# A change to a kernel

A Trainium2 kernel in raw Bass. Each change is traced through the code before it is run; then its result is given, and at the end why.

## The inputs

From the reference program:

~~~python
kernel_name = 'mk_conv_seq_d2_conv_nchw512_r4_6c5825'
~~~

The reference program's inputs, by name, type and shape:

~~~text
x: float32 [32, 128, 32, 32]
L0_conv_gn_w: float32 [128]
L0_conv_gn_b: float32 [128]
L0_conv_qkv_w: float32 [384, 128]
L0_conv_qkv_b: float32 [384]
L0_conv_proj_w: float32 [128, 128]
L0_conv_proj_b: float32 [128]
L1_conv_Wq: float32 [16, 128]
L1_conv_bq: float32 [16]
L1_conv_Wk: float32 [16, 128]
L1_conv_bk: float32 [16]
L1_conv_Wv: float32 [128, 128]
L1_conv_bv: float32 [128]
L1_conv_gamma: float32 [1]
~~~

## The kernel

This version passes the check below. Parts that the changes do not touch are left out, as marked.

~~~python
from contextlib import ExitStack
import concourse.bass as bass
from concourse import mybir
F32 = mybir.dt.float32
F16 = mybir.dt.float16
ALU = mybir.AluOpType
ACT = mybir.ActivationFunctionType
AX = mybir.AxisListType
IMAGES = 32
C = 128
N = 1024
HALF = 512
TILES = N // C
PER_HALF = TILES // 2
CQK = C // 8
GROUP = C // 32
EPS = 1e-5
W_UP = 64.0
P_UP = 4096.0
STACK = 96
BN = 6
class Image:
# ... lines 23 to 25 left out
    def before(self, d):
        q = self.p - d
        return Image(self.pair + q // 2, q % 2)
    def exists(self):
        return not isinstance(self.n, int) or 0 <= self.n < IMAGES
def every_iteration(engine, body):
    for it in range(3):
        body(Image(it // 2, it % 2))
    with engine.Fori(1, IMAGES // 2 - 1) as pair:
        body(Image(pair, 1))
        body(Image(pair + 1, 0))
    for it in range(IMAGES - 1, IMAGES + 3):
        body(Image(it // 2, it % 2))
def build(nc, x, gn_w, gn_b, qkv_w, qkv_b, proj_w, proj_b, Wq, bq, Wk, bk, Wv, bv, gamma, out):
    ctx = ExitStack()
    with ctx:
        def sb(name, shape, dt=F32):
            return ctx.enter_context(nc.sbuf_tensor(name, shape, dt))
        def sem(name):
            return ctx.enter_context(nc.semaphore(name))
# ... lines 46 to 52 left out
        w_head = sb("w_head", [C, 3, C], F16)
        w_tail = sb("w_tail", [C, 3, C], F16)
        w1_qk = sb("w1_qk", [2 * CQK, C])
        w1_qk_t = sb("w1_qk_t", [C, 2, C])
        w1_v = sb("w1_v", [C, C])
        w1_v_t = sb("w1_v_t", [C, C])
        gnw = sb("gnw", [C, 1])
# ... lines 60 to 62 left out
        b_v = sb("b_v", [C, 1])
        b_proj = sb("b_proj", [C, 1])
        bias0 = sb("bias0", [C, 1])
        b1_q = sb("b1_q", [C, 1])
        b1_k = sb("b1_k", [C, 1])
        b1_v = sb("b1_v", [C, 1])
        gam = sb("gam", [C, 1])
        gam_down = sb("gam_down", [C, 1])
# ... lines 71 to 83 left out
        v_head = sb("v_head", [C, TILES, C], F16)
        v_tail = sb("v_tail", [C, TILES, C], F16)
        x1 = sb("x1", [C, 2, N])
        qk1_32 = sb("qk1_32", [C, 2, 2, HALF])
        qk1 = sb("qk1", [C, 2, 2, N], F16)
        v1_head = sb("v1_head", [C, TILES, C], F16)
        v1_tail = sb("v1_tail", [C, TILES, C], F16)
# ... lines 91 to 97 left out
        scores = [ctx.enter_context(nc.psum_tensor(f"scores{l}", [C, N], F32)) for l in range(2)]
        turned = [ctx.enter_context(nc.psum_tensor(f"turned{l}", [C, HALF], F32)) for l in range(2)]
        side = [ctx.enter_context(nc.psum_tensor(f"side{l}", [C, HALF], F32)) for l in range(2)]
        setup_loaded = sem("setup_loaded")
        waited = sem("waited")
        waited_dve = sem("waited_dve")
        zeroed = sem("zeroed")
        consts_made = sem("consts_made")
        setup_pe = sem("setup_pe")
        setup_dve = sem("setup_dve")
# ... lines 108 to 117 left out
        qk_out = sem("qk_out")
        qk_headed = sem("qk_headed")
        qk_tailed = sem("qk_tailed")
# ... lines 121 to 123 left out
        qk1_made = sem("qk1_made")
        qk1_out = sem("qk1_out")
        qk1_headed = sem("qk1_headed")
        qk1_tailed = sem("qk1_tailed")
# ... lines 128 to 142 left out
        attended = [sem(f"attended{l}") for l in range(2)]
        block = ctx.enter_context(nc.Block())
        GN_STEPS = 10
        SETUP_DVE_ALL = 14
        QK_PLACES = ((5, 0), (5, 1), (6, 0), (7, 0))
        QK_BANK = (1, 1, 1, 0)
        N_LOADS = 21
        K_SIDE, Q_SIDE = 1, 0
        def tile_of(layer, it, k):
            if layer == 0:
                return it, k
            return (it.before(2), k + 4) if k < 4 else (it.before(1), k - 4)
        def previous_tile(layer, it, k):
            return tile_of(layer, it.before(1), 7) if k == 0 else tile_of(layer, it, k - 1)
        def skip(im):
            return not im.exists()
        @block.sync
        def _(sp):
            col = lambda v: v.rearrange("(p a) -> p a", a=1)
            loads = [(w_qkv[:, j, :], qkv_w[j * C:(j + 1) * C, :]) for j in range(3)]
            loads += [(w_proj[:, :], proj_w), (w1_v[:, :], Wv), (w1_qk[0:CQK, :], Wq),
                      (w1_qk[CQK:2 * CQK, :], Wk), (gnw[:, :], col(gn_w)), (gnb[:, :], col(gn_b)),
                      (b_q[:, :], col(qkv_b[0:C])), (b_k[:, :], col(qkv_b[C:2 * C])),
                      (b_v[:, :], col(qkv_b[2 * C:3 * C])), (b_proj[:, :], col(proj_b)),
                      (b1_v[:, :], col(bv)), (gam[:, :], col(gamma).partition_broadcast(C))]
            sp.dma_start(x_raw[:, :], x_img[0]).then_inc(x_loaded[0], 16)
            for dst, src in loads:
                sp.dma_start(dst, src).then_inc(setup_loaded, 16)
            sp.wait_ge(zeroed, 2)
            for r in range(0, STACK, 32):
                sp.dma_start(b1_q[r:r + CQK, :], col(bq)).then_inc(setup_loaded, 16)
                sp.dma_start(b1_k[r:r + CQK, :], col(bk)).then_inc(setup_loaded, 16)
            def load_x(im):
                sp.wait_ge(x_biased, im.n)
                sp.wait_ge(h32_done, im.n)
                sp.wait_ge(h_head_done, im.n)
                sp.dma_start(x_raw[:, :], x_img[im.n]).then_inc(x_loaded[im.p], 16)
            def body(it):
                nxt, second, first = it.before(-1), it.before(3), it.before(2)
                if not skip(nxt):
                    load_x(nxt)
                if not skip(second):
                    sp.wait_ge(y_done, second.n * 2 + 2)
                    sp.dma_start(out_img[second.n, :, HALF:N], y[:, 1, :]).then_inc(y_stored[1], 16)
                if not skip(first):
                    sp.wait_ge(y_done, first.n * 2 + 1)
                    sp.dma_start(out_img[first.n, :, 0:HALF], y[:, 0, :]).then_inc(y_stored[0], 16)
            every_iteration(sp, body)
            for h in range(2):
                sp.wait_ge(y_stored[h], 16 * IMAGES)
        @block.gpsimd
        def _(pool):
            nc.gpsimd.memset(b1_q[:, :], 0.0).then_inc(zeroed, 1)
            nc.gpsimd.memset(b1_k[:, :], 0.0).then_inc(zeroed, 1)
            nc.gpsimd.memset(w1_qk_t[:, :, :], 0.0).then_inc(consts_made, 1)
            nc.gpsimd.memset(ident[:, :], 0.0).then_inc(consts_made, 1)
            nc.gpsimd.memset(group_mean[:, :], 1.0 / GROUP).then_inc(consts_made, 1)
            pool.wait_ge(consts_made, 3)
            nc.gpsimd.affine_select(out=ident[:, :], in_=ident[:, :], compare_op=ALU.not_equal, fill=1.0,
                                    base=0, pattern=[[-1, C]], channel_multiplier=1).then_inc(consts_made, 1)
            gm = group_mean[:, :].rearrange("p (g e) -> p g e", e=GROUP)
            nc.gpsimd.affine_select(out=gm, in_=gm, compare_op=ALU.is_ge, fill=0.0, base=0,
# ... lines 205 to 211 left out
            def stand_apart():
                pool.sem_inc(waited, 1)
            def normalise(layer, it, k):
                im, t = tile_of(layer, it, k)
                if skip(im):
                    return
                pool.wait_ge(inverted[layer], im.n * TILES + t + 1)
                stand_apart()
                nc.gpsimd.tensor_scalar(prob[layer][:, t % 2, :], prob[layer][:, t % 2, :],
                                        rinv[layer][:, t:t + 1], P_UP, ALU.mult,
                                        ALU.mult).then_inc(normed[layer], 1)
# ... lines 223 to 233 left out
            def h_tail_out(im):
                pool.wait_ge(h_head_done, im.n + 1)
                pool.wait_ge(h32_done, im.n + 1)
                nc.gpsimd.tensor_tensor(h_tail[:, im.p, :], h32[:, :], h_head[:, im.p, :],
                                        ALU.subtract).then_inc(h_tail_done, 1)
            def y_out(im, h):
                cols = slice(h * HALF, (h + 1) * HALF)
                pool.wait_ge(y_scaled, im.n * 2 + h + 1)
                pool.wait_ge(x1_biased, im.n + 1)
                nc.gpsimd.tensor_tensor(y[:, h, :], y[:, h, :], x1[:, im.p, cols],
                                        ALU.add).then_inc(y_done, 1)
            def qk1_head_out(im, j):
                s, h = (K_SIDE, Q_SIDE)[j % 2], j // 2
                pool.wait_ge(qk1_out, im.n * 4 + j + 1)
                stand_apart()
                nc.gpsimd.tensor_scalar(qk1[0:STACK, im.p, s, h * HALF:(h + 1) * HALF],
                                        qk1_32[0:STACK, s, h, :], 1.0, 0.0, ALU.mult,
                                        ALU.add).then_inc(qk1_headed, 1)
            def x_bias(im):
                pool.wait_ge(x_loaded[im.p], im.pair * 16 + 16)
                stand_apart()
                if isinstance(im.n, int) and im.n == 0:
                    pool.wait_ge(setup_dve, SETUP_DVE_ALL)
                if not (isinstance(im.n, int) and im.n < 2):
                    pool.wait_ge(x1_done, im.n * 2 - 2)
                    stand_apart()
                nc.gpsimd.tensor_scalar(xb[:, im.p, :], x_raw[:, :], bias0[:, 0:1], 1.0, ALU.add,
                                        ALU.mult).then_inc(x_biased, 1)
            def qk_split(im, j):
                s, h = (K_SIDE, K_SIDE, Q_SIDE, Q_SIDE)[j], j % 2
                pool.wait_ge(qk_out, im.n * 4 + j + 1)
                stand_apart()
                nc.gpsimd.tensor_scalar(qk_head[:, im.p, s, h * HALF:(h + 1) * HALF], qk32[:, s, h, :],
                                        1.0, 0.0, ALU.mult, ALU.add).then_inc(qk_headed, 1)
                pool.wait_ge(qk_headed, im.n * 4 + j + 1)
                nc.gpsimd.tensor_tensor(qk_tail[:, im.p, s, h * HALF:(h + 1) * HALF], qk32[:, s, h, :],
                                        qk_head[:, im.p, s, h * HALF:(h + 1) * HALF],
                                        ALU.subtract).then_inc(qk_tailed, 1)
            def body(it):
                nxt, l0, l1 = it.before(-1), it.before(1), it.before(2)
                for k in range(8):
                    if k in (1, 4) and not skip(l0):
                        qk1_head_out(l0, 1 if k == 1 else 3)
                    if k == 4 and not skip(nxt):
                        h_tail_out(nxt)
                    if k == 6 and not skip(nxt):
                        qk_split(nxt, 1)
                    normalise(0, it, k)
                    if k in (0, 3) and not skip(l0):
                        qk1_head_out(l0, 0 if k == 0 else 2)
                    if k in (5, 6, 7) and not skip(nxt):
                        qk_split(nxt, (0, 2, 3)[k - 5])
                    normalise(1, it, k)
                    if k == 0 and not skip(it.before(3)):
                        y_out(it.before(3), 1)
                    if k == 2 and not skip(l1):
                        pool.wait_ge(v1_made, l1.n * 2 + 2)
                        stand_apart()
                        nc.gpsimd.tensor_scalar(x1[:, l1.p, :], x1[:, l1.p, :], gam_bv[:, 0:1], 1.0,
                                                ALU.add, ALU.mult).then_inc(x1_biased, 1)
                    if k == 2 and not skip(nxt):
                        gn_rsqrt(nxt)
                    if k == 3 and not skip(nxt):
                        h_full(nxt)
                        x_bias(nxt)
                    if k == 4 and not skip(l1):
                        y_out(l1, 0)
# ... lines 301 to 309 left out
        def _(act):
            def exponent(layer, it, k):
                im, t = tile_of(layer, it, k)
                if skip(im):
                    return
                act.wait_ge(maxed[layer], im.n * TILES + t + 1)
                if not (isinstance(im.n, int) and im.n * TILES + t < 2):
                    act.wait_ge(transposed[layer], (im.n * TILES + t - 1) * 2)
                nc.scalar.activation(prob[layer][:, t % 2, :], scores[layer][:, :], ACT.Exp,
                                     bias=nmax[layer][:, t:t + 1], scale=1.0,
                                     accum_out=rsum[layer][:, t:t + 1]).then_inc(exped[layer], 1)
            def pt_head_out(layer, it, k, h):
                im, t = previous_tile(layer, it, k)
                if skip(im):
                    return
                act.wait_ge(transposed[layer], im.n * 16 + t * 2 + h + 1)
                at = (t % PER_HALF) * C
                nc.scalar.activation(
                    pt_head[layer][:, t // PER_HALF, PER_HALF * h:PER_HALF * (h + 1), at:at + C],
                    turned[layer][:, :].rearrange("p (j n) -> p j n", n=C), ACT.Copy
                ).then_inc(pt_headed[layer], 1)
            def qk_copy_out(im, j):
                s, h = (K_SIDE, K_SIDE, Q_SIDE, Q_SIDE)[j], j % 2
                act.wait_ge(qk_made, im.n * 4 + j + 1)
                if not (isinstance(im.n, int) and im.n == 0):
                    act.wait_ge(qk_tailed, im.n * 4 + j - 3)
                elif j == 0:
                    act.wait_ge(setup_dve, SETUP_DVE_ALL)
                src = side[QK_BANK[j]][:, :]
                bias, scale = (b_q, C ** -0.5 / W_UP) if s == Q_SIDE else (b_k, 1.0 / W_UP)
                nc.scalar.activation(qk32[:, s, h, :], src, ACT.Identity, bias=bias[:, 0:1],
                                     scale=scale).then_inc(qk_out, 1)
            def qk1_copy_out(im, j):
                s, h = (K_SIDE, Q_SIDE)[j % 2], j // 2
                act.wait_ge(qk1_made, im.n * 4 + j + 1)
                if not (isinstance(im.n, int) and im.n == 0):
                    act.wait_ge(qk1_tailed, im.n * 4 + j - 3)
                bias = b1_k if s == K_SIDE else b1_q
                nc.scalar.activation(qk1_32[:, s, h, :], side[0][:, :], ACT.Identity,
                                     bias=bias[:, 0:1], scale=1.0).then_inc(qk1_out, 1)
            def h_head_out(im):
                act.wait_ge(gn_dve, im.n * GN_STEPS + GN_STEPS)
                if not (isinstance(im.n, int) and im.n < 2):
                    act.wait_ge(v_made, im.n * 2 - 2)
                nc.scalar.activation(h_head[:, im.p, :], x_raw[:, :], ACT.Identity, bias=gs[:, 5:6],
                                     scale=gs[:, 4:5]).then_inc(h_head_done, 1)
            def y_scale(im, h):
                act.wait_ge(attended[1], im.n * 2 + h + 1)
                if not (isinstance(im.n, int) and im.n == 0):
                    act.wait_ge(y_stored[h], im.n * 16)
                nc.scalar.activation(y[:, h, :], side[1][:, :], ACT.Copy,
                                     scale=gam_down[:, 0:1]).then_inc(y_scaled, 1)
            def v_head_out(im, h):
                act.wait_ge(v_made, im.n * 2 + h + 1)
                nc.scalar.activation(v_head[:, PER_HALF * h:PER_HALF * (h + 1), :],
                                     side[0][:, :].rearrange("p (t c) -> p t c", c=C), ACT.Copy,
                                     scale=1.0 / W_UP).then_inc(v_headed, 1)
            def v1_head_out(im, h):
                act.wait_ge(v1_made, im.n * 2 + h + 1)
                nc.scalar.activation(v1_head[:, PER_HALF * h:PER_HALF * (h + 1), :],
                                     side[1][:, :].rearrange("p (t c) -> p t c", c=C),
                                     ACT.Copy).then_inc(v1_headed, 1)
            def extra(it, k, place):
                nxt, l0, l1 = it.before(-1), it.before(1), it.before(2)
                if k in (0, 3) and not skip(l0):
                    qk1_copy_out(l0, (0 if k == 0 else 2) + place)
                if k == 1 and not skip(l1):
                    v1_head_out(l1, place)
                if k == 4 and not skip(it):
                    v_head_out(it, place)
                if (k, place) in QK_PLACES and not skip(nxt):
                    qk_copy_out(nxt, QK_PLACES.index((k, place)))
            def body(it):
                for k in range(8):
                    pt_head_out(0, it, k, 0)
                    pt_head_out(1, it, k, 0)
                    exponent(0, it, k)
                    extra(it, k, 0)
                    pt_head_out(0, it, k, 1)
                    exponent(1, it, k)
                    pt_head_out(1, it, k, 1)
                    extra(it, k, 1)
                    if k == 0 and not skip(it.before(3)):
                        y_scale(it.before(3), 1)
                    if k == 3 and not skip(it.before(-1)):
                        h_head_out(it.before(-1))
                    if k == 4 and not skip(it.before(2)):
                        y_scale(it.before(2), 0)
# ... lines 398 to 403 left out
        def _(dve):
# ... lines 405 to 411 left out
            def invert(layer, it, k):
                im, t = tile_of(layer, it, k)
                if skip(im):
                    return
                dve.wait_ge(exped[layer], im.n * TILES + t + 1)
                nc.vector.reciprocal(rinv[layer][:, t:t + 1],
                                     rsum[layer][:, t:t + 1]).then_inc(inverted[layer], 1)
            def pt_tail_out(layer, it, k, h):
                im, t = previous_tile(layer, it, k)
                if skip(im):
                    return
                dve.wait_ge(pt_headed[layer], im.n * 16 + t * 2 + h + 1)
                at = (t % PER_HALF) * C
                part = (slice(None), t // PER_HALF, slice(PER_HALF * h, PER_HALF * (h + 1)),
                        slice(at, at + C))
                nc.vector.tensor_tensor(pt_tail[layer][part],
                                        turned[layer][:, :].rearrange("p (j n) -> p j n", n=C),
                                        pt_head[layer][part], ALU.subtract).then_inc(pt_tailed[layer], 1)
            def gn_first(im, h):
                s = im.n * GN_STEPS
                if h == 0:
                    dve.wait_ge(x_loaded[im.p], im.pair * 16 + 16)
                    if not (isinstance(im.n, int) and im.n == 0):
                        dve.wait_ge(h32_done, im.n)
                        dve.wait_ge(h_head_done, im.n)
                nc.vector.bn_stats(stats[:, h, :], x_raw[:, h * HALF:(h + 1) * HALF]).then_inc(gn_dve, 1)
                if h == 1:
                    dve.wait_ge(gn_dve, s + 2)
                    dve.sem_inc(waited_dve, 1)
                    nc.vector.bn_aggr(mv[:, :], stats[:, :, :]).then_inc(gn_dve, 1)
# ... lines 442 to 455 left out
            def gn_third(im):
                dve.wait_ge(gn_pe, im.n * 2 + 2)
                nc.vector.tensor_scalar(gs[:, 6:7], side[1][:, 1:2], EPS, 1.0, ALU.add,
                                        ALU.mult).then_inc(gn_dve, 1)
# ... lines 460 to 468 left out
                    dve.wait_ge(gn_dve, s + 9)
                    op = nc.vector.tensor_tensor(gs[:, 5:6], gnb[:, 0:1], gs[:, 7:8], ALU.subtract)
                op.then_inc(gn_dve, 1)
            def qk1_split(im, j):
                s, h = (K_SIDE, Q_SIDE)[j % 2], j // 2
                r = 32 if s == K_SIDE else 64
                cols = slice(h * HALF, (h + 1) * HALF)
                dve.wait_ge(qk1_headed, im.n * 4 + j + 1)
                nc.vector.tensor_tensor(qk1[r:r + 32, im.p, s, cols], qk1_32[r:r + 32, s, h, :],
                                        qk1[r:r + 32, im.p, s, cols], ALU.subtract).then_inc(qk1_tailed, 1)
            def v_tail_out(im, h):
                dve.wait_ge(v_headed, im.n * 2 + h + 1)
                part = (slice(None), slice(PER_HALF * h, PER_HALF * (h + 1)), slice(None))
                nc.vector.scalar_tensor_tensor(out=v_tail[part],
                                               in0=side[0][:, :].rearrange("p (t c) -> p t c", c=C),
                                               scalar=1.0 / W_UP, in1=v_head[part], op0=ALU.mult,
                                               op1=ALU.subtract).then_inc(v_tailed, 1)
            def v1_tail_out(im, h):
                dve.wait_ge(v1_headed, im.n * 2 + h + 1)
                part = (slice(None), slice(PER_HALF * h, PER_HALF * (h + 1)), slice(None))
                nc.vector.tensor_tensor(v1_tail[part], side[1][:, :].rearrange("p (t c) -> p t c", c=C),
                                        v1_head[part], ALU.subtract).then_inc(v1_tailed, 1)
            def x1_out(im, h):
                cols = slice(h * HALF, (h + 1) * HALF)
                dve.wait_ge(attended[0], im.n * 2 + h + 1)
                dve.wait_ge(x_biased, im.n + 1)
                if not (isinstance(im.n, int) and im.n < 2):
                    dve.wait_ge(y_done, (im.n - 2) * 2 + h + 1)
                nc.vector.scalar_tensor_tensor(out=x1[:, im.p, cols], in0=side[0][:, :], scalar=1.0 / P_UP,
                                               in1=xb[:, im.p, cols], op0=ALU.mult,
                                               op1=ALU.add).then_inc(x1_done, 1)
# ... lines 500 to 515 left out
            dve.wait_ge(setup_pe, 3)
            nc.vector.tensor_copy(w_vproj_t[:, :], scores[0][:, 2 * C:3 * C]).then_inc(setup_dve, 1)
            dve.wait_ge(setup_pe, 4)
            nc.vector.tensor_copy(w1_v_t[:, :], scores[0][:, 3 * C:4 * C]).then_inc(setup_dve, 1)
            dve.wait_ge(setup_pe, 5)
            dve.wait_ge(consts_made, 1)
            for s in range(2):
                src = scores[1][:, s * CQK:(s + 1) * CQK].rearrange("p (a c) -> p a c", a=1)
                dst = w1_qk_t[:, s, 0:STACK].rearrange("p (a c) -> p a c", c=32)[:, :, 0:CQK]
                nc.vector.tensor_copy(dst, src.to_broadcast([C, 3, CQK])).then_inc(setup_dve, 1)
            dve.wait_ge(setup_pe, 6)
            nc.vector.tensor_scalar(w_head[:, 2, :], scores[1][:, 2 * C:3 * C], W_UP, 1.0,
                                    ALU.mult, ALU.mult).then_inc(setup_dve, 1)
            dve.wait_ge(setup_dve, 9)
            nc.vector.scalar_tensor_tensor(out=w_tail[:, 2, :], in0=scores[1][:, 2 * C:3 * C],
                                           scalar=W_UP, in1=w_head[:, 2, :], op0=ALU.mult,
                                           op1=ALU.subtract).then_inc(setup_dve, 1)
            dve.wait_ge(setup_pe, 7)
            nc.vector.tensor_tensor(bias0[:, :], scores[1][:, C:C + 1], b_proj[:, :], ALU.add).then_inc(setup_dve, 1)
            nc.vector.tensor_scalar(gam_down[:, :], gam[:, :], 1.0 / P_UP, 1.0, ALU.mult, ALU.mult).then_inc(setup_dve, 1)
            nc.vector.tensor_tensor(gam_bv[:, :], gam[:, :], b1_v[:, :], ALU.mult).then_inc(setup_dve, 1)
            nc.vector.tensor_scalar(b_q[:, :], b_q[:, :], C ** -0.5, 1.0, ALU.mult, ALU.mult).then_inc(setup_dve, 1)
            def extra(it, k, place):
                nxt, l0, l1 = it.before(-1), it.before(1), it.before(2)
                if k in (0, 1, 3, 4) and place == 1 and not skip(l0):
                    qk1_split(l0, (0, 1, None, 2, 3)[k])
                if k == 1 and not skip(l1):
                    v1_tail_out(l1, place)
                if k == 4 and not skip(it):
                    v_tail_out(it, place)
            def gn_step(it, k, step):
                if k == 2 and not skip(it.before(-1)):
                    gn_second(it.before(-1), step)
                if k == 3 and not skip(it.before(-1)):
                    gn_fourth(it.before(-1), step)
            def body(it):
                nxt, l0 = it.before(-1), it.before(1)
                for k in range(8):
                    row_max(0, it, k)
                    pt_tail_out(0, it, k, 0)
                    gn_step(it, k, 0)
                    row_max(1, it, k)
                    gn_step(it, k, 1)
                    pt_tail_out(1, it, k, 0)
                    gn_step(it, k, 2)
                    invert(0, it, k)
                    extra(it, k, 0)
                    pt_tail_out(0, it, k, 1)
                    invert(1, it, k)
                    pt_tail_out(1, it, k, 1)
                    extra(it, k, 1)
                    if k in (0, 1) and not skip(nxt):
                        gn_first(nxt, k)
                    if k == 2 and not skip(nxt):
                        gn_third(nxt)
                    if k == 2 and not skip(l0):
                        x1_out(l0, 1)
                    if k == 6 and not skip(it):
                        x1_out(it, 0)
            every_iteration(dve, body)
        @block.tensor
        def _(pe):
            mm = nc.tensor.matmul
            def split_product(dst, a_head, a_tail, b_head, b_tail, start=True, stop=True):
                mm(dst, a_head, b_head, start=start, stop=False)
                mm(dst, a_head, b_tail, start=False, stop=False)
                return mm(dst, a_tail, b_head, start=False, stop=stop)
            def score(layer, it, k):
# ... lines 584 to 596 left out
                                             qk_head[:, im.p, Q_SIDE, rows], qk_tail[:, im.p, Q_SIDE, rows],
                                             qk_head[:, im.p, K_SIDE, cols], qk_tail[:, im.p, K_SIDE, cols])
                else:
                    if t in (0, 4):
                        pe.wait_ge(qk1_tailed, im.n * 4 + (3 if t == 0 else 4))
                    for h in range(2):
                        cols = slice(h * HALF, (h + 1) * HALF)
                        last = mm(scores[1][:, cols], qk1[0:STACK, im.p, Q_SIDE, rows],
                                  qk1[0:STACK, im.p, K_SIDE, cols], start=True, stop=True)
                last.then_inc(scored[layer], 1)
            def transpose_half(layer, it, k, h):
                im, t = previous_tile(layer, it, k)
                if skip(im):
                    return
                if h == 0:
                    pe.wait_ge(normed[layer], im.n * TILES + t + 1)
                if not (isinstance(im.n, int) and im.n * 16 + t * 2 + h == 0):
                    pe.wait_ge(pt_tailed[layer], im.n * 16 + t * 2 + h)
                for j in range(PER_HALF):
                    m = (PER_HALF * h + j) * C
                    last = nc.tensor.transpose(turned[layer][:, j * C:(j + 1) * C],
                                               prob[layer][:, t % 2, m:m + C], ident[:, :])
                last.then_inc(transposed[layer], 1)
            def attend(layer, im, h, t):
                if skip(im):
                    return
                if t == 0:
                    pe.wait_ge(pt_tailed[layer], im.n * 16 + 8 * (h + 1))
                    if layer == 0:
                        pe.wait_ge(v_tailed, im.n * 2 + 2)
                        if h == 1:
                            pe.wait_ge(qk1_out, im.n * 4 + 2)
                    else:
                        pe.wait_ge(v1_tailed, im.n * 2 + 2)
                        ahead = im.before(-3)
                        if h == 0 and not skip(ahead):
                            pe.wait_ge(gn_dve, ahead.n * GN_STEPS + 7)
                        elif h == 1 and not skip(ahead):
                            pe.wait_ge(qk_out, ahead.n * 4 + 3)
                        elif h == 1:
                            pe.wait_ge(y_scaled, im.n * 2 + 1)
                head, tail = (v_head, v_tail) if layer == 0 else (v1_head, v1_tail)
                last = split_product(side[layer][:, :], head[:, t, :], tail[:, t, :],
                                     pt_head[layer][:, h, t, :], pt_tail[layer][:, h, t, :],
                                     start=(t == 0), stop=(t == TILES - 1))
                if t == TILES - 1:
                    last.then_inc(attended[layer], 1)
            def qk_project(im, j):
                s, h = (K_SIDE, K_SIDE, Q_SIDE, Q_SIDE)[j], j % 2
                first = isinstance(im.n, int) and im.n == 0
                if j == 0:
                    pe.wait_ge(h_tail_done, im.n + 1)
                    pe.wait_ge(h_head_done, im.n + 1)
                    if not skip(im.before(3)):
                        pe.wait_ge(y_scaled, im.n * 2 - 5)
                elif j == 3:
                    if not first:
                        pe.wait_ge(x1_done, im.n * 2 - 1)
                else:
                    pe.wait_ge(qk_out, im.n * 4 + j)
                cols = slice(h * HALF, (h + 1) * HALF)
                split_product(side[QK_BANK[j]][:, :], w_head[:, s, :], w_tail[:, s, :],
                              h_head[:, im.p, cols], h_tail[:, im.p, cols]).then_inc(qk_made, 1)
            def v_project(im, h):
                if h == 0:
                    if not skip(im.before(1)):
                        pe.wait_ge(qk1_out, im.n * 4)
                    elif isinstance(im.n, int):
                        pe.wait_ge(setup_dve, SETUP_DVE_ALL)
                        pe.wait_ge(qk_out, 4)
                else:
                    pe.wait_ge(v_tailed, im.n * 2 + 1)
                for j in range(PER_HALF):
                    rows = slice((PER_HALF * h + j) * C, (PER_HALF * h + j + 1) * C)
                    last = split_product(side[0][:, j * C:(j + 1) * C], h_head[:, im.p, rows],
                                         h_tail[:, im.p, rows],
                                         w_head[:, 2, :], w_tail[:, 2, :])
                last.then_inc(v_made, 1)
            def qk1_project(im, j):
                s, h = (K_SIDE, Q_SIDE)[j % 2], j // 2
                pe.wait_ge(x1_done, im.n * 2 + h + 1)
                if j == 0:
                    if not skip(im.before(-1)):
                        pe.wait_ge(qk_out, im.n * 4 + 8)
                elif j != 2:
                    pe.wait_ge(qk1_out, im.n * 4 + j)
                cols = slice(h * HALF, (h + 1) * HALF)
                mm(side[0][:, :], w1_qk_t[:, s, :], x1[:, im.p, cols], start=True,
                   stop=True).then_inc(qk1_made, 1)
            def v1_project(im, h):
                if h == 0:
                    if not skip(im.before(1)):
                        pe.wait_ge(y_scaled, im.n * 2)
                else:
                    pe.wait_ge(v1_tailed, im.n * 2 + 1)
                for j in range(PER_HALF):
                    rows = slice((PER_HALF * h + j) * C, (PER_HALF * h + j + 1) * C)
                    last = mm(side[1][:, j * C:(j + 1) * C], x1[:, im.p, rows], w1_v_t[:, :],
                              start=True, stop=True)
                last.then_inc(v1_made, 1)
            def gn_product(im, step):
                if step == 0:
                    if not skip(im.before(3)):
                        pe.wait_ge(v1_tailed, im.n * 2 - 4)
                    pe.wait_ge(gn_dve, im.n * GN_STEPS + 3)
                    src = mv[:, 0:1]
                else:
                    pe.wait_ge(gn_dve, im.n * GN_STEPS + 6)
                    src = gs[:, 2:3]
                mm(side[1][:, step:step + 1], group_mean[:, :], src, start=True,
                   stop=True).then_inc(gn_pe, 1)
# ... lines 708 to 710 left out
            for j in range(2):
                nc.tensor.transpose(scores[0][:, j * C:(j + 1) * C], w_qkv[:, j, :], ident[:, :]).then_inc(setup_pe, 1)
            nc.tensor.transpose(scores[0][:, 2 * C:3 * C], w_proj[:, :], ident[:, :]).then_inc(setup_pe, 1)
            nc.tensor.transpose(scores[0][:, 3 * C:4 * C], w1_v[:, :], ident[:, :]).then_inc(setup_pe, 1)
            nc.tensor.transpose(scores[1][:, 0:2 * CQK], w1_qk[:, :],
                                ident[0:2 * CQK, 0:2 * CQK]).then_inc(setup_pe, 1)
            gn_product(Image(0, 0), 1)
            pe.wait_ge(setup_dve, 8)
            mm(scores[1][:, 2 * C:3 * C], w_qkv[:, 2, :], w_vproj_t[:, :], start=True, stop=True).then_inc(setup_pe, 1)
            pe.wait_ge(setup_dve, 10)
            mm(scores[1][:, C:C + 1], w_vproj_t[:, :], b_v[:, :], start=True, stop=True).then_inc(setup_pe, 1)
            pe.wait_ge(setup_dve, SETUP_DVE_ALL)
            for j in range(4):
                qk_project(Image(0, 0), j)
            def extra(it, k, place):
                nxt, l0, l1 = it.before(-1), it.before(1), it.before(2)
                if k in (0, 3) and not skip(l0):
                    qk1_project(l0, (0 if k == 0 else 2) + place)
                if k == 1 and not skip(l1):
                    v1_project(l1, place)
                if k == 2 and not skip(nxt):
                    gn_product(nxt, place)
                if k == 4 and not skip(it):
                    v_project(it, place)
                if (k, place) in QK_PLACES and not skip(nxt):
                    qk_project(nxt, QK_PLACES.index((k, place)))
            def body(it):
                l0, l1 = it.before(1), it.before(2)
                attends = {0: (1, it.before(3), 1, 4), 1: (0, l0, 1, 0), 2: (0, l0, 1, 4),
                           3: (1, l1, 0, 0), 4: (1, l1, 0, 4), 5: (0, it, 0, 0), 6: (0, it, 0, 4),
                           7: (1, l1, 1, 0)}
                for k in range(8):
                    layer, im, h, t = attends[k]
                    score(0, it, k)
                    transpose_half(0, it, k, 0)
                    attend(layer, im, h, t)
                    extra(it, k, 0)
                    score(1, it, k)
                    transpose_half(1, it, k, 0)
                    attend(layer, im, h, t + 1)
                    transpose_half(0, it, k, 1)
                    attend(layer, im, h, t + 2)
                    attend(layer, im, h, t + 3)
                    transpose_half(1, it, k, 1)
                    extra(it, k, 1)
            every_iteration(pe, body)
_INS = ['x', 'L0_conv_gn_w', 'L0_conv_gn_b', 'L0_conv_qkv_w', 'L0_conv_qkv_b', 'L0_conv_proj_w',
        'L0_conv_proj_b', 'L1_conv_Wq', 'L1_conv_bq', 'L1_conv_Wk', 'L1_conv_bk', 'L1_conv_Wv',
        'L1_conv_bv', 'L1_conv_gamma']
def kernel(**inputs):
# ... lines 761 to 766 left out
    for name in _INS:
        a = _np.ascontiguousarray(inputs[name])
        arrays[f"in_{name}_dram"] = a
        args.append(nc.dram_tensor(f"in_{name}_dram", a.shape, _mybir.dt.from_np(a.dtype), kind="ExternalInput").ap())
    out = nc.dram_tensor("out_dram", inputs['x'].shape, _mybir.dt.float32, kind="ExternalOutput").ap()
# ... lines 772 to 775 left out
~~~

## The check

Each version is built for the chip and then run in the instruction-level simulator with its race detector on. The run must end, and the outputs must be finite and agree with the reference within bounds. A version can fail by a data race, a semaphore race, a deadlock, NaN or inf, wrong values, a read of memory that it has not written, or a refusal by the build. The simulator fills memory that was never written with NaN and refuses most reads of bytes that still belong to an earlier tile.

## Change 1, to the kernel above

~~~diff
--- before.py
+++ after.py
@@ -53,7 +53,7 @@
         w_head = sb("w_head", [C, 3, C], F16)
         w_tail = sb("w_tail", [C, 3, C], F16)
         w1_qk = sb("w1_qk", [2 * CQK, C])
-        w1_qk_t = sb("w1_qk_t", [C, 2, C])
+        w1_qk_t = sb("w1_qk_t", [C, STACK])
         w1_v = sb("w1_v", [C, C])
         w1_v_t = sb("w1_v_t", [C, C])
         gnw = sb("gnw", [C, 1])
@@ -63,8 +63,7 @@
         b_v = sb("b_v", [C, 1])
         b_proj = sb("b_proj", [C, 1])
         bias0 = sb("bias0", [C, 1])
-        b1_q = sb("b1_q", [C, 1])
-        b1_k = sb("b1_k", [C, 1])
+        b1_qk = sb("b1_qk", [C, 1])
         b1_v = sb("b1_v", [C, 1])
         gam = sb("gam", [C, 1])
         gam_down = sb("gam_down", [C, 1])
@@ -84,7 +83,7 @@
         v_head = sb("v_head", [C, TILES, C], F16)
         v_tail = sb("v_tail", [C, TILES, C], F16)
         x1 = sb("x1", [C, 2, N])
-        qk1_32 = sb("qk1_32", [C, 2, 2, HALF])
+        qk1_32 = sb("qk1_32", [C, 2, HALF])
         qk1 = sb("qk1", [C, 2, 2, N], F16)
         v1_head = sb("v1_head", [C, TILES, C], F16)
         v1_tail = sb("v1_tail", [C, TILES, C], F16)
@@ -143,10 +142,11 @@
         attended = [sem(f"attended{l}") for l in range(2)]
         block = ctx.enter_context(nc.Block())
         GN_STEPS = 10
-        SETUP_DVE_ALL = 14
+        SETUP_DVE_ALL = 15
+        V_PLACES = ((3, 1), (4, 0))
         QK_PLACES = ((5, 0), (5, 1), (6, 0), (7, 0))
         QK_BANK = (1, 1, 1, 0)
-        N_LOADS = 21
+        N_LOADS = 18
         K_SIDE, Q_SIDE = 1, 0
         def tile_of(layer, it, k):
             if layer == 0:
@@ -168,10 +168,9 @@
             sp.dma_start(x_raw[:, :], x_img[0]).then_inc(x_loaded[0], 16)
             for dst, src in loads:
                 sp.dma_start(dst, src).then_inc(setup_loaded, 16)
-            sp.wait_ge(zeroed, 2)
-            for r in range(0, STACK, 32):
-                sp.dma_start(b1_q[r:r + CQK, :], col(bq)).then_inc(setup_loaded, 16)
-                sp.dma_start(b1_k[r:r + CQK, :], col(bk)).then_inc(setup_loaded, 16)
+            sp.wait_ge(zeroed, 1)
+            for r, src in ((0, bq), (32, bq), (64, bk)):
+                sp.dma_start(b1_qk[r:r + CQK, :], col(src)).then_inc(setup_loaded, 16)
             def load_x(im):
                 sp.wait_ge(x_biased, im.n)
                 sp.wait_ge(h32_done, im.n)
@@ -192,9 +191,8 @@
                 sp.wait_ge(y_stored[h], 16 * IMAGES)
         @block.gpsimd
         def _(pool):
-            nc.gpsimd.memset(b1_q[:, :], 0.0).then_inc(zeroed, 1)
-            nc.gpsimd.memset(b1_k[:, :], 0.0).then_inc(zeroed, 1)
-            nc.gpsimd.memset(w1_qk_t[:, :, :], 0.0).then_inc(consts_made, 1)
+            nc.gpsimd.memset(b1_qk[:, :], 0.0).then_inc(zeroed, 1)
+            nc.gpsimd.memset(w1_qk_t[:, :], 0.0).then_inc(consts_made, 1)
             nc.gpsimd.memset(ident[:, :], 0.0).then_inc(consts_made, 1)
             nc.gpsimd.memset(group_mean[:, :], 1.0 / GROUP).then_inc(consts_made, 1)
             pool.wait_ge(consts_made, 3)
@@ -242,13 +240,6 @@
                 pool.wait_ge(x1_biased, im.n + 1)
                 nc.gpsimd.tensor_tensor(y[:, h, :], y[:, h, :], x1[:, im.p, cols],
                                         ALU.add).then_inc(y_done, 1)
-            def qk1_head_out(im, j):
-                s, h = (K_SIDE, Q_SIDE)[j % 2], j // 2
-                pool.wait_ge(qk1_out, im.n * 4 + j + 1)
-                stand_apart()
-                nc.gpsimd.tensor_scalar(qk1[0:STACK, im.p, s, h * HALF:(h + 1) * HALF],
-                                        qk1_32[0:STACK, s, h, :], 1.0, 0.0, ALU.mult,
-                                        ALU.add).then_inc(qk1_headed, 1)
             def x_bias(im):
                 pool.wait_ge(x_loaded[im.p], im.pair * 16 + 16)
                 stand_apart()
@@ -272,15 +263,11 @@
             def body(it):
                 nxt, l0, l1 = it.before(-1), it.before(1), it.before(2)
                 for k in range(8):
-                    if k in (1, 4) and not skip(l0):
-                        qk1_head_out(l0, 1 if k == 1 else 3)
                     if k == 4 and not skip(nxt):
                         h_tail_out(nxt)
                     if k == 6 and not skip(nxt):
                         qk_split(nxt, 1)
                     normalise(0, it, k)
-                    if k in (0, 3) and not skip(l0):
-                        qk1_head_out(l0, 0 if k == 0 else 2)
                     if k in (5, 6, 7) and not skip(nxt):
                         qk_split(nxt, (0, 2, 3)[k - 5])
                     normalise(1, it, k)
@@ -339,14 +326,12 @@
                 bias, scale = (b_q, C ** -0.5 / W_UP) if s == Q_SIDE else (b_k, 1.0 / W_UP)
                 nc.scalar.activation(qk32[:, s, h, :], src, ACT.Identity, bias=bias[:, 0:1],
                                      scale=scale).then_inc(qk_out, 1)
-            def qk1_copy_out(im, j):
-                s, h = (K_SIDE, Q_SIDE)[j % 2], j // 2
-                act.wait_ge(qk1_made, im.n * 4 + j + 1)
+            def qk1_copy_out(im, h):
+                act.wait_ge(qk1_made, im.n * 2 + h + 1)
                 if not (isinstance(im.n, int) and im.n == 0):
-                    act.wait_ge(qk1_tailed, im.n * 4 + j - 3)
-                bias = b1_k if s == K_SIDE else b1_q
-                nc.scalar.activation(qk1_32[:, s, h, :], side[0][:, :], ACT.Identity,
-                                     bias=bias[:, 0:1], scale=1.0).then_inc(qk1_out, 1)
+                    act.wait_ge(qk1_tailed, im.n * 2 + h - 1)
+                nc.scalar.activation(qk1_32[0:STACK, h, :], side[0][0:STACK, :], ACT.Identity,
+                                     bias=b1_qk[0:STACK, 0:1], scale=1.0).then_inc(qk1_out, 1)
             def h_head_out(im):
                 act.wait_ge(gn_dve, im.n * GN_STEPS + GN_STEPS)
                 if not (isinstance(im.n, int) and im.n < 2):
@@ -371,24 +356,24 @@
                                      ACT.Copy).then_inc(v1_headed, 1)
             def extra(it, k, place):
                 nxt, l0, l1 = it.before(-1), it.before(1), it.before(2)
-                if k in (0, 3) and not skip(l0):
-                    qk1_copy_out(l0, (0 if k == 0 else 2) + place)
+                if k in (0, 3) and place == 0 and not skip(l0):
+                    qk1_copy_out(l0, k // 3)
                 if k == 1 and not skip(l1):
                     v1_head_out(l1, place)
-                if k == 4 and not skip(it):
-                    v_head_out(it, place)
+                if (k, place) in V_PLACES and not skip(it):
+                    v_head_out(it, V_PLACES.index((k, place)))
                 if (k, place) in QK_PLACES and not skip(nxt):
                     qk_copy_out(nxt, QK_PLACES.index((k, place)))
             def body(it):
                 for k in range(8):
                     pt_head_out(0, it, k, 0)
                     pt_head_out(1, it, k, 0)
+                    extra(it, k, 0)
                     exponent(0, it, k)
-                    extra(it, k, 0)
                     pt_head_out(0, it, k, 1)
                     exponent(1, it, k)
+                    extra(it, k, 1)
                     pt_head_out(1, it, k, 1)
-                    extra(it, k, 1)
                     if k == 0 and not skip(it.before(3)):
                         y_scale(it.before(3), 1)
                     if k == 3 and not skip(it.before(-1)):
@@ -469,13 +454,19 @@
                     dve.wait_ge(gn_dve, s + 9)
                     op = nc.vector.tensor_tensor(gs[:, 5:6], gnb[:, 0:1], gs[:, 7:8], ALU.subtract)
                 op.then_inc(gn_dve, 1)
-            def qk1_split(im, j):
-                s, h = (K_SIDE, Q_SIDE)[j % 2], j // 2
-                r = 32 if s == K_SIDE else 64
+            def qk1_split(im, h):
                 cols = slice(h * HALF, (h + 1) * HALF)
-                dve.wait_ge(qk1_headed, im.n * 4 + j + 1)
-                nc.vector.tensor_tensor(qk1[r:r + 32, im.p, s, cols], qk1_32[r:r + 32, s, h, :],
-                                        qk1[r:r + 32, im.p, s, cols], ALU.subtract).then_inc(qk1_tailed, 1)
+                dve.wait_ge(qk1_out, im.n * 2 + h + 1)
+                nc.vector.tensor_copy(qk1[0:64, im.p, Q_SIDE, cols], qk1_32[0:64, h, :])
+                nc.vector.tensor_copy(qk1[64:96, im.p, K_SIDE, cols], qk1_32[64:96, h, :])
+                nc.vector.tensor_copy(qk1[0:32, im.p, K_SIDE, cols],
+                                      qk1_32[64:96, h, :]).then_inc(qk1_headed, 1)
+                dve.wait_ge(qk1_headed, im.n * 2 + h + 1)
+                nc.vector.tensor_tensor(qk1[64:96, im.p, Q_SIDE, cols], qk1_32[0:32, h, :],
+                                        qk1[0:32, im.p, Q_SIDE, cols], ALU.subtract)
+                nc.vector.tensor_tensor(qk1[32:64, im.p, K_SIDE, cols], qk1_32[64:96, h, :],
+                                        qk1[64:96, im.p, K_SIDE, cols],
+                                        ALU.subtract).then_inc(qk1_tailed, 1)
             def v_tail_out(im, h):
                 dve.wait_ge(v_headed, im.n * 2 + h + 1)
                 part = (slice(None), slice(PER_HALF * h, PER_HALF * (h + 1)), slice(None))
@@ -519,14 +510,13 @@
             nc.vector.tensor_copy(w1_v_t[:, :], scores[0][:, 3 * C:4 * C]).then_inc(setup_dve, 1)
             dve.wait_ge(setup_pe, 5)
             dve.wait_ge(consts_made, 1)
-            for s in range(2):
-                src = scores[1][:, s * CQK:(s + 1) * CQK].rearrange("p (a c) -> p a c", a=1)
-                dst = w1_qk_t[:, s, 0:STACK].rearrange("p (a c) -> p a c", c=32)[:, :, 0:CQK]
-                nc.vector.tensor_copy(dst, src.to_broadcast([C, 3, CQK])).then_inc(setup_dve, 1)
+            for r, s in ((0, 0), (32, 0), (64, 1)):
+                nc.vector.tensor_copy(w1_qk_t[:, r:r + CQK],
+                                      scores[1][:, s * CQK:(s + 1) * CQK]).then_inc(setup_dve, 1)
             dve.wait_ge(setup_pe, 6)
             nc.vector.tensor_scalar(w_head[:, 2, :], scores[1][:, 2 * C:3 * C], W_UP, 1.0,
                                     ALU.mult, ALU.mult).then_inc(setup_dve, 1)
-            dve.wait_ge(setup_dve, 9)
+            dve.wait_ge(setup_dve, 10)
             nc.vector.scalar_tensor_tensor(out=w_tail[:, 2, :], in0=scores[1][:, 2 * C:3 * C],
                                            scalar=W_UP, in1=w_head[:, 2, :], op0=ALU.mult,
                                            op1=ALU.subtract).then_inc(setup_dve, 1)
@@ -537,12 +527,12 @@
             nc.vector.tensor_scalar(b_q[:, :], b_q[:, :], C ** -0.5, 1.0, ALU.mult, ALU.mult).then_inc(setup_dve, 1)
             def extra(it, k, place):
                 nxt, l0, l1 = it.before(-1), it.before(1), it.before(2)
-                if k in (0, 1, 3, 4) and place == 1 and not skip(l0):
-                    qk1_split(l0, (0, 1, None, 2, 3)[k])
+                if k in (0, 3) and place == 1 and not skip(l0):
+                    qk1_split(l0, k // 3)
                 if k == 1 and not skip(l1):
                     v1_tail_out(l1, place)
-                if k == 4 and not skip(it):
-                    v_tail_out(it, place)
+                if (k, place) in V_PLACES and not skip(it):
+                    v_tail_out(it, V_PLACES.index((k, place)))
             def gn_step(it, k, step):
                 if k == 2 and not skip(it.before(-1)):
                     gn_second(it.before(-1), step)
@@ -558,20 +548,21 @@
                     gn_step(it, k, 1)
                     pt_tail_out(1, it, k, 0)
                     gn_step(it, k, 2)
+                    extra(it, k, 0)
                     invert(0, it, k)
-                    extra(it, k, 0)
                     pt_tail_out(0, it, k, 1)
                     invert(1, it, k)
-                    pt_tail_out(1, it, k, 1)
                     extra(it, k, 1)
-                    if k in (0, 1) and not skip(nxt):
-                        gn_first(nxt, k)
-                    if k == 2 and not skip(nxt):
-                        gn_third(nxt)
                     if k == 2 and not skip(l0):
                         x1_out(l0, 1)
                     if k == 6 and not skip(it):
                         x1_out(it, 0)
+                    pt_tail_out(1, it, k, 1)
+                    if k == 0 and not skip(nxt):
+                        gn_first(nxt, 0)
+                        gn_first(nxt, 1)
+                    if k == 2 and not skip(nxt):
+                        gn_third(nxt)
             every_iteration(dve, body)
         @block.tensor
         def _(pe):
@@ -597,8 +588,8 @@
                                              qk_head[:, im.p, Q_SIDE, rows], qk_tail[:, im.p, Q_SIDE, rows],
                                              qk_head[:, im.p, K_SIDE, cols], qk_tail[:, im.p, K_SIDE, cols])
                 else:
-                    if t in (0, 4):
-                        pe.wait_ge(qk1_tailed, im.n * 4 + (3 if t == 0 else 4))
+                    if t == 0:
+                        pe.wait_ge(qk1_tailed, im.n * 2 + 2)
                     for h in range(2):
                         cols = slice(h * HALF, (h + 1) * HALF)
                         last = mm(scores[1][:, cols], qk1[0:STACK, im.p, Q_SIDE, rows],
@@ -625,7 +616,7 @@
                     if layer == 0:
                         pe.wait_ge(v_tailed, im.n * 2 + 2)
                         if h == 1:
-                            pe.wait_ge(qk1_out, im.n * 4 + 2)
+                            pe.wait_ge(qk1_out, im.n * 2 + 1)
                     else:
                         pe.wait_ge(v1_tailed, im.n * 2 + 2)
                         ahead = im.before(-3)
@@ -660,7 +651,7 @@
             def v_project(im, h):
                 if h == 0:
                     if not skip(im.before(1)):
-                        pe.wait_ge(qk1_out, im.n * 4)
+                        pe.wait_ge(qk1_out, im.n * 2)
                     elif isinstance(im.n, int):
                         pe.wait_ge(setup_dve, SETUP_DVE_ALL)
                         pe.wait_ge(qk_out, 4)
@@ -672,17 +663,12 @@
                                          h_tail[:, im.p, rows],
                                          w_head[:, 2, :], w_tail[:, 2, :])
                 last.then_inc(v_made, 1)
-            def qk1_project(im, j):
-                s, h = (K_SIDE, Q_SIDE)[j % 2], j // 2
+            def qk1_project(im, h):
                 pe.wait_ge(x1_done, im.n * 2 + h + 1)
-                if j == 0:
-                    if not skip(im.before(-1)):
-                        pe.wait_ge(qk_out, im.n * 4 + 8)
-                elif j != 2:
-                    pe.wait_ge(qk1_out, im.n * 4 + j)
-                cols = slice(h * HALF, (h + 1) * HALF)
-                mm(side[0][:, :], w1_qk_t[:, s, :], x1[:, im.p, cols], start=True,
-                   stop=True).then_inc(qk1_made, 1)
+                if h == 0 and not skip(im.before(-1)):
+                    pe.wait_ge(qk_out, im.n * 4 + 8)
+                mm(side[0][0:STACK, :], w1_qk_t[:, :], x1[:, im.p, h * HALF:(h + 1) * HALF],
+                   start=True, stop=True).then_inc(qk1_made, 1)
             def v1_project(im, h):
                 if h == 0:
                     if not skip(im.before(1)):
@@ -715,23 +701,23 @@
             nc.tensor.transpose(scores[1][:, 0:2 * CQK], w1_qk[:, :],
                                 ident[0:2 * CQK, 0:2 * CQK]).then_inc(setup_pe, 1)
             gn_product(Image(0, 0), 1)
-            pe.wait_ge(setup_dve, 8)
+            pe.wait_ge(setup_dve, 9)
             mm(scores[1][:, 2 * C:3 * C], w_qkv[:, 2, :], w_vproj_t[:, :], start=True, stop=True).then_inc(setup_pe, 1)
-            pe.wait_ge(setup_dve, 10)
+            pe.wait_ge(setup_dve, 11)
             mm(scores[1][:, C:C + 1], w_vproj_t[:, :], b_v[:, :], start=True, stop=True).then_inc(setup_pe, 1)
             pe.wait_ge(setup_dve, SETUP_DVE_ALL)
             for j in range(4):
                 qk_project(Image(0, 0), j)
             def extra(it, k, place):
                 nxt, l0, l1 = it.before(-1), it.before(1), it.before(2)
-                if k in (0, 3) and not skip(l0):
-                    qk1_project(l0, (0 if k == 0 else 2) + place)
+                if k in (0, 3) and place == 0 and not skip(l0):
+                    qk1_project(l0, k // 3)
                 if k == 1 and not skip(l1):
                     v1_project(l1, place)
                 if k == 2 and not skip(nxt):
                     gn_product(nxt, place)
-                if k == 4 and not skip(it):
-                    v_project(it, place)
+                if (k, place) in V_PLACES and not skip(it):
+                    v_project(it, V_PLACES.index((k, place)))
                 if (k, place) in QK_PLACES and not skip(nxt):
                     qk_project(nxt, QK_PLACES.index((k, place)))
             def body(it):
@@ -751,8 +737,8 @@
                     transpose_half(0, it, k, 1)
                     attend(layer, im, h, t + 2)
                     attend(layer, im, h, t + 3)
+                    extra(it, k, 1)
                     transpose_half(1, it, k, 1)
-                    extra(it, k, 1)
             every_iteration(pe, body)
 _INS = ['x', 'L0_conv_gn_w', 'L0_conv_gn_b', 'L0_conv_qkv_w', 'L0_conv_qkv_b', 'L0_conv_proj_w',
         'L0_conv_proj_b', 'L1_conv_Wq', 'L1_conv_bq', 'L1_conv_Wk', 'L1_conv_bk', 'L1_conv_Wv',
~~~

### Trace

1. Hunks in order.
- `w1_qk_t` becomes [C, 96]; `b1_q` and `b1_k` merge into `b1_qk`; `qk1_32` becomes [C, 2, HALF].
- `SETUP_DVE_ALL` 15, `N_LOADS` 18, new `V_PLACES`.
- SP: `zeroed` 1, three bias loads. Pool: one bias memset, 2-D weight memset, `qk1_head_out` and its calls removed.
- ACT: `qk1_copy_out` per half; `extra` 0 before `exponent(0)`, `extra` 1 before `pt_head_out(1,..,1)`.
- DVE: `qk1_split` makes heads and tails; setup copies are three; waits 9→10; `extra`, `x1_out`, `gn_first`, `gn_third` move.
- PE: two `qk1_project` calls into side[0][0:96]; `qk1_tailed`/`qk1_out`/`setup_dve` waits renumbered; v_project moves to (3,1),(4,0); `extra` 1 precedes `transpose_half(1,..,1)`.

2. Setup loads: 3 + 4 weights + gnw, gnb, b_q, b_k, b_v, b_proj, b1_v, gam = 15, plus 3 = 18, equal to `N_LOADS`. The old total was 15+6 = 21. `zeroed` now gets one increment, and SP waits for 1.

3. setup_dve: the old wait for 9 followed `w_head[:,2]`, so 8 stood after two copies. Three copies give 9, w_head 10, w_tail 11, bias0 12, gam_down 13, gam_bv 14, b_q 15. PE waits 9 before writing the scores[1] bank that the copies read, 11 before the bias column, then 15. All match.

4. Are the stacked contents right? Wq goes to columns 0:16 and 32:48, Wk to 64:80, and the rest stays zero from the memset, ordered by `dve.wait_ge(consts_made, 1)`. Biases land on the same rows over zeros. So qk1_32 rows 0:32 and 32:64 hold q, 64:96 hold k. Q_SIDE gets head, head, and at 64:96 q minus head. K_SIDE gets head at 0:32, tail at 32:64, head at 64:96. The 96-row product is qh·kh + qh·kt + qt·kh, as before. Every row 0:96 of both sides is written.

5. Operand legality. `qk1_32[0:32]` with `qk1[0:32]` both start in quadrant 0; the second subtract has both inputs at 64. The Trainium skill's VectorE page ties the hang and the compiler's refusal to SBUF inputs that start in different quadrants; outputs at 64 and 32 do not count there. The matmul has 96 columns of fp32 weights and 512 output columns: one bank. ACT reads and writes 96 partitions from 0.

6. Read after write inside `qk1_split`: the first subtract reads rows written by the first copy, which has no increment. The third copy increments `qk1_headed`, and DVE waits 2n+h+1 on it. The skill's TensorE page calls the DVE queue strict FIFO, and its VectorE page says the drain separates ops and that a semaphore removes the stale read. Here the semaphore sits on a later DVE op than the writer, with another op between them, so the writer has drained. The first subtract's output likewise precedes the second, which increments `qk1_tailed`.

7. qk1_32 reuse: ACT for image n half h waits 2n+h-1; image n-1 half h ends as number 2(n-1)+h+1, the same. Image 0 needs none. qk1 reuse: image it-1's buffer was last read by image it-3's scores at k=3 of the previous trip; qk1_made of the new image follows those PE reads.

8. side[0] through a middle trip.
- k=0: qk1_project(l0,0) waits x1_done 2n+1 and qk_out 4n+8, covering bank 0's j=3.
- k=1: attend(0,l0,1) waits qk1_out 2n+1.
- k=2: x1_out(l0,1) drains it; k=3 qk1_project(l0,1) waits x1_done 2n+2.
- (3,1): v_project(it,0) waits qk1_out 2·it = 2·l0+2. (4,0): v_tailed 2·it+1.
- k=5: attend waits v_tailed 2·it+2. (7,0): qk_project j=3 waits x1_done 2·it+1.
For it=0, v_project waits 15 and qk_out 4. For it=32 the skipped qk_out wait has no j=3 use before it. No bank use is left open.

9. Does the earlier v_project overwrite v_head, which is single? attend(0,l0,1,4..7) ends at PE k=2; v_made comes later on PE, in program order, and ACT waits on it; v_tail follows v_headed. Its inputs h_head/h_tail for `it` were gated by qk_project in the previous trip, and h_head's next writer waits v_made.

10. Could the reordered queues cross? PE: extra0, score1, T1h0, T0h1, extra1, T1h1. ACT: pth0h0, pth1h0, extra0, exp0, pth0h1, exp1, extra1, pth1h1. PE extra0 needs only earlier slots: x1_done of k=2, y_scaled of k=0, v_tailed from (3,1). At k=1, place 1 needs v1_tailed 2n+1 from DVE extra0, behind ptt1h0, whose PE source T1h0 is already past. At k=2 place 1 needs gn_dve+6; the gn steps precede DVE extra0. At (3,1): PE v_project needs ACT extra0; ACT then DVE extra1 follow, all ahead of T1h1's consumers. No circle on printed lines.

11. gn_third follows ptt1h1 at k=2; attend(1,l1,0) at k=3 waits gn_dve+7, and T1h1 of k=2 precedes it on PE. gn_first does both halves at k=0: it waits x_loaded, h32_done and h_head_done first, and bn_aggr still waits s+2. The load at SP starts with body(it) and needs only the previous trip. mv's earlier reader on PE finished before h_head_done of the prior image. Bodies of gn_second, gn_rsqrt, h_full and row_max are left out, with gn_fourth and score partly so; no change is printed in the left-out lines.

12. score(1) at k=4, t=0 waits qk1_tailed 2n+2; the split is at DVE (3,1), fed by ACT (3,0). Its PE-side source is (3,0). Dropping the t=4 wait loses nothing, since both halves are covered at t=0. Removing Pool's copies removes only qk1_out waits; DVE now has that wait itself, and qk1_headed has one incrementer, DVE.

13. Weighing: counts, banks and values agree. The riskiest new access is the subtract that reads a head whose copy carries no increment, closed by `dve.wait_ge(qk1_headed, im.n * 2 + h + 1)` on a later in-order copy. The forecast is that the version passes.

Verdict before the run: it passes the check (chance of passing: 86 in 100).

### Result

The version passed the check.

## Why change 1 passed

A near version failed with a data race:

~~~text
RaceCondition: Serialization hazard (Pool instruction with Q7 core 4 reading SBUF partitions 64-79 then Pool instruction with Q7 core 0 reading SBUF partitions 64-79): the earlier instruction is Pool instruction #45 and engine Pool is only synchronized with Pool instructions through #44 when the current instruction issues; two Q7 cores both reading, or both writing, the same 16 SBUF partitions at the same time can corrupt data and hang the Pool engine (seen on trn2 hardware). Make the Pool engine wait for the earlier instruction's completion before it issues the current one.
Earlier instruction:
[cut]
~~~

From that version to this one:

~~~diff
--- before.py
+++ after.py
@@ -241,12 +241,4 @@
                 nc.gpsimd.tensor_tensor(y[:, h, :], y[:, h, :], x1[:, im.p, cols],
                                         ALU.add).then_inc(y_done, 1)
-            def qk1_head_out(im, h):
-                cols = slice(h * HALF, (h + 1) * HALF)
-                pool.wait_ge(qk1_out, im.n * 2 + h + 1)
-                stand_apart()
-                nc.gpsimd.tensor_scalar(qk1[0:64, im.p, Q_SIDE, cols], qk1_32[0:64, h, :],
-                                        1.0, 0.0, ALU.mult, ALU.add).then_inc(qk1_headed, 1)
-                nc.gpsimd.tensor_scalar(qk1[64:96, im.p, K_SIDE, cols], qk1_32[64:96, h, :],
-                                        1.0, 0.0, ALU.mult, ALU.add).then_inc(qk1_headed, 1)
             def x_bias(im):
                 pool.wait_ge(x_loaded[im.p], im.pair * 16 + 16)
@@ -272,6 +264,4 @@
                 nxt, l0, l1 = it.before(-1), it.before(1), it.before(2)
                 for k in range(8):
-                    if k in (0, 3) and not skip(l0):
-                        qk1_head_out(l0, k // 3)
                     if k == 4 and not skip(nxt):
                         h_tail_out(nxt)
@@ -468,6 +458,9 @@
                 cols = slice(h * HALF, (h + 1) * HALF)
                 dve.wait_ge(qk1_out, im.n * 2 + h + 1)
-                nc.vector.tensor_copy(qk1[0:32, im.p, K_SIDE, cols], qk1_32[64:96, h, :])
-                dve.wait_ge(qk1_headed, im.n * 4 + h * 2 + 2)
+                nc.vector.tensor_copy(qk1[0:64, im.p, Q_SIDE, cols], qk1_32[0:64, h, :])
+                nc.vector.tensor_copy(qk1[64:96, im.p, K_SIDE, cols], qk1_32[64:96, h, :])
+                nc.vector.tensor_copy(qk1[0:32, im.p, K_SIDE, cols],
+                                      qk1_32[64:96, h, :]).then_inc(qk1_headed, 1)
+                dve.wait_ge(qk1_headed, im.n * 2 + h + 1)
                 nc.vector.tensor_tensor(qk1[64:96, im.p, Q_SIDE, cols], qk1_32[0:32, h, :],
                                         qk1[0:32, im.p, Q_SIDE, cols], ALU.subtract)
~~~

The riskiest place is the move of the stacked head copies. The head copies from `qk1_32` to `qk1` now need operands that start at partition 64 (before, only the VectorE subtract had them), and the passing version gives all of them to VectorE, for example `nc.vector.tensor_copy(qk1[64:96, im.p, K_SIDE, cols], qk1_32[64:96, h, :])`. Printed Pool compute operands start at partition 0, as the removed `qk1[0:STACK, ...]` copy did, so core k always has the same 16 partitions.

The near version kept Pool copies, one with input `qk1_32[64:96, h, :]`. Counted from start 64, core 0 reads partitions 64-79. The message has core 4 reading them in Pool instruction #45, which fits an operand starting at 0 and reaching past partition 64. The copy of `qk1_32[0:64, h, :]` uses cores 0 to 3 only, so #45 is likely an earlier full-width Pool instruction. Pool was synchronized only through #44; `pool.wait_ge(qk1_out, ...)` waits on ScalarE and proves nothing about #45. The rule that decides comes from the message.

On VectorE the remaining risk is read after write: `dve.wait_ge(qk1_headed, im.n * 2 + h + 1)`, met by the third copy, stands before both subtracts. A version without it was not run.

On a chip. No chip run of this version is shown, and a pass in the simulator leaves that open.

The trace in hindsight. The forecast was right. Steps 6 and 12 carry it: the heads are on VectorE, with the `qk1_headed` wait before the subtracts. Neither step names the Q7 cores, so the real reason to keep a start-64 operand off Pool is missing.

Step 10, "PE extra0 needs only earlier slots", gives an incomplete list: it also needs `gn_dve`, `qk_out`, `h_head_done`, `h_tail_done`, `v1_tailed`, the `y_scaled` of k=4 and the `x1_done` of k=6. All are earlier. Step 12, "removes only qk1_out waits": the block also held `stand_apart()`, an increment of `waited`.

The counts 18, 15 and 2n+h-1 recount correctly. Steps 10 and 11 lean on left-out `gn_second`. The moved `x1_out` was not tested against `pt_tail_out`. The pass settles the deadlock doubt in the simulator.

To carry over. When narrow partition slices are assigned to Pool or moved off it, count the Q7 cores from each operand's start partition and look for a Pool completion wait between instructions whose starts differ; a wait on another engine's semaphore need not supply it.
